# A change to a kernel

A Trainium2 kernel in raw Bass. Each change is traced through the code before it is run; then its result is given, and at the end why.

## The inputs

From the reference program:

~~~python
kernel_name = 'mk_vit_tower_d1_tok_img768_r4_e442e7'
~~~

The reference program's inputs, by name, type and shape:

~~~text
x: float32 [64, 3, 224, 224]
L0_tok_W: float32 [192, 768]
L0_tok_b: float32 [192]
L0_attn_qkv_w: float32 [576, 192]
L0_attn_qkv_b: float32 [576]
L0_attn_ln_g: float32 [192]
L0_attn_ln_b: float32 [192]
L0_ffn_W1: float32 [8, 768, 192]
L0_ffn_b1: float32 [8, 768]
L0_ffn_W2: float32 [8, 192, 768]
L0_ffn_b2: float32 [8, 192]
L0_ffn_Wr1: float32 [192, 192]
L0_ffn_br1: float32 [192]
L0_ffn_Wr2: float32 [8, 192]
L0_ffn_br2: float32 [8]
~~~

## The kernel

This version passes the check below. Parts that the changes do not touch are left out, as marked.

~~~python
from contextlib import ExitStack
import concourse.bass as bass
from concourse import mybir
F32 = mybir.dt.float32
F16 = mybir.dt.float16
BF16 = mybir.dt.bfloat16
U32 = mybir.dt.uint32
I32 = mybir.dt.int32
U16 = mybir.dt.uint16
ALU = mybir.AluOpType
ACT = mybir.ActivationFunctionType
AX = mybir.AxisListType
P = 128
IMAGES = 64
TOKENS = 196
DIM = 192
HI = DIM - P
PATCH_DIM = 768
PCH = PATCH_DIM // P
HEADS = 12
HEAD_DIM = 16
HG = 4
GROUPS = HEADS // HG
ROWS = 2 * HEAD_DIM
HALF = TOKENS // 2
PAIR = 2
PAIRS = IMAGES // PAIR
COLS = PAIR * TOKENS
TILES = PAIR * 2
STEPS = GROUPS * PAIR
ALL_STEPS = PAIRS * STEPS
BETA = 0.2
# ... lines 33 to 38 stand in the diff
W_SCALE = 2.0 ** 10
BODY_PAIRS = 2
BODY_STEPS = BODY_PAIRS * STEPS
BODIES = PAIRS // BODY_PAIRS
DRAIN = 3
EXPERTS = 8
HIDDEN = 768
FCH = HIDDEN // P
# ... lines 47 to 50 left out
T = 512
TJ = T // P
NT = (2 * ROWS_ALL + EXPERTS * (T - 1)) // T
CAP = ROWS_ALL
# ... lines 55 to 57 left out
PACK = 5 * HIDDEN + 2 * FCH * DIM + DIM
# ... lines 59 to 61 left out
MID = 4
GATE_BLOCKS = 3
def wait(eng, sem, value):
    if not isinstance(value, int) or value > 0:
        eng.wait_ge(sem, value)
# ... lines 67 to 71 left out
        self.there = not isinstance(body, int) or 0 <= self.s < ALL_STEPS
# ... lines 73 to 76 left out
        self.first = k % STEPS == 0
        self.before = body + (k // STEPS) // 2
class Pair:
    def __init__(self, body, kk, ahead):
        k = kk // STEPS + ahead
        self.u = body * BODY_PAIRS + k
        self.there = not isinstance(body, int) or 0 <= self.u < PAIRS
        self.q = k % 2
        self.before = body + k // 2
def run_bodies(eng, step):
    step(0, -1)
    for kk in range(BODY_STEPS):
        step(0, kk)
    with eng.Fori(1, BODIES - 1) as body:
        for kk in range(BODY_STEPS):
            step(body, kk)
    for kk in range(BODY_STEPS + DRAIN):
        step(BODIES - 1, kk)
def attention_phase(nc, x_t, w_tok, w_qk_a, w_qk_b, w_v_a, w_v_b, b_tok, b_qk, b_v, ln_cols, row_consts, ident_in,
                    h_dram, att_dram):
    ctx = ExitStack()
    with ctx:
        def sb(name, shape, dt=F32):
            return ctx.enter_context(nc.sbuf_tensor(name, shape, dt))
        def ps(name, shape, dt=F32):
            return ctx.enter_context(nc.psum_tensor(name, shape, dt))
        def sem(name):
            return ctx.enter_context(nc.semaphore(name))
        wtok = sb("wtok", [P, PCH, DIM])
        wtok_h = sb("wtok_h", [P, PCH, DIM], F16)
        wtok_l = sb("wtok_l", [P, PCH, DIM], F16)
        wqk_a = sb("wqk_a", [P, 2 * GROUPS, P])
# ... lines 109 to 125 stand in the diff
        ident = sb("ident", [P, P])
        ident16 = sb("ident16", [P, P], F16)
# ... lines 128 to 141 left out
        xt_a = sb("xt_a", [P, COLS])
        xt_b = sb("xt_b", [P, COLS])
# ... lines 144 to 154 stand in the diff
        row_max = [sb(f"row_max{i}", [HALF, 2, HG]) for i in range(2)]
        max_parts = [sb(f"max_parts{i}", [HALF, 2, P], F16) for i in range(2)]
        probs = [sb(f"probs{i}", [HALF, HG, 2, TOKENS]) for i in range(2)]
# ... lines 158 to 164 left out
        p_bank = [ps(f"p_bank{i}", [P, 512]) for i in range(2)]
# ... lines 166 to 169 left out
        weights_in = sem("weights_in")
        consts_set = sem("consts_set")
# ... lines 172 to 175 left out
        p_ready = [sem(f"p_ready{i}") for i in range(2)]
# ... lines 177 to 186 left out
        x_high = sem("x_high")
        x_split = sem("x_split")
# ... lines 189 to 197 stand in the diff
        max_ready = sem("max_ready")
        max_hi_ready = sem("max_hi_ready")
# ... lines 200 to 202 left out
        t_ready = sem("t_ready")
        probs_ready = sem("probs_ready")
        o_ready = sem("o_ready")
        mixed_ready = sem("mixed_ready")
        back_ready = sem("back_ready")
# ... lines 208 to 244 stand in the diff
                if pr.there:
                    sp.wait_ge(h_ready, 2 * pr.u + 2)
                    sp.dma_start(rows(h_dram, pr), h_buf[:]).then_inc(h_stored, 16)
            def store_att(pr):
                if pr.there:
                    sp.wait_ge(att_ready, (pr.u + 1) * STEPS)
                    sp.dma_start(rows(att_dram, pr), att[pr.q][:]).then_inc(att_stored[pr.q], 16)
            def step(body, kk):
                k = kk % STEPS
                if kk == -1:
# ... lines 255 to 271 stand in the diff
                    store_h(Pair(body, kk, 2))
            run_bodies(sp, step)
            sp.wait_ge(h_stored, 16 * PAIRS)
            for i in range(2):
                sp.wait_ge(att_stored[i], 16 * PAIRS // 2)
        @block.tensor
        def _(pe):
            pe.wait_ge(wtok_split, 2)
# ... lines 280 to 286 stand in the diff
                    out = p_bank[half][0:HALF, c * DIM:(c + 1) * DIM]
                    for f in range(PCH):
                        nc.tensor.matmul(out, x_hi[:, f, tokens], wtok_h[:, f, :], start=(f == 0), stop=False)
                        nc.tensor.matmul(out, x_hi[:, f, tokens], wtok_l[:, f, :], start=False, stop=False)
                        ins = nc.tensor.matmul(out, x_lo[:, f, tokens], wtok_h[:, f, :], start=False,
                                               stop=(f == PCH - 1))
                    if c == 1:
                        ins.then_inc(p_ready[half], 1)
            def claim(pr, n):
                if n < 2:
                    wait(pe, v_ready, PAIR * (pr.u - 1) + n + 1)
# ... lines 298 to 304 stand in the diff
                    if n == 0:
                        pe.wait_ge(xn_ready, pr.u + 1)
                    bank, ready = claim(pr, n)
                    for c in range(TILES):
                        last = nc.tensor.transpose(bank[:, c * HALF:(c + 1) * HALF], xn[:, c, n, :],
                                                   ident[0:HALF, 0:HALF])
                    last.then_inc(ready, 1)
            def project_qk(pr, i):
                if pr.there:
                    if i == 0:
                        pe.wait_ge(x_split, 4 * (pr.u + 1))
                    bank, ready = claim(pr, 2 + i)
                    out = bank[:, 0:COLS]
                    nc.tensor.matmul(out, wqk_ah[:, i, :], x_ah[:], start=True, stop=False)
# ... lines 319 to 329 stand in the diff
                    for c in tiles:
                        t0 = (2 * im + c) * HALF
                        tokens = slice(t0, t0 + HALF)
                        out = p_bank[im][0:HALF, c * DIM:(c + 1) * DIM]
                        nc.tensor.matmul(out, x_ah[:, tokens], wv_ah[:], start=True, stop=False)
# ... lines 335 to 341 stand in the diff
                if st.there:
                    pe.wait_ge(mixed_ready, st.s + 1)
                    pe.wait_ge(max_rows_ready, min(st.s + 3, ALL_STEPS) if isinstance(st.s, int) else st.s + 3)
                    wait(pe, att_ready, st.s)
                    for u in range(2):
                        last = nc.tensor.transpose(m_bank[0:HALF, u * P:(u + 1) * P],
                                                   mixed[st.odd][:, u * HALF:(u + 1) * HALF], ident[:])
                    last.then_inc(back_ready, 1)
# ... lines 350 to 352 left out
            def scores(st, heads):
                if st.there:
                    if st.first and heads[0] == 0:
                        pe.wait_ge(q_stacked, (st.pair + 1) * STACKED)
                        pe.wait_ge(k_stacked, (st.pair + 1) * STACKED)
                    for hh in heads:
                        head = HG * st.group + hh
                        wait(pe, max_ready, HG * st.s + hh - 1)
                        for u in range(2):
                            last = nc.tensor.matmul(s_bank[hh % 2][0:HALF, u, 0:TOKENS],
# ... lines 363 to 365 left out
                        last.then_inc(s_ready, 1)
            def scores_less_max(st, heads):
                if st.there:
                    if heads[0] == 0:
                        pe.wait_ge(max_rows_ready, st.s + 1)
                    for hh in heads:
                        head = HG * st.group + hh
                        wait(pe, probs_ready, HG * st.s + hh - 1)
                        for v in range(2):
                            out = t_bank[hh % 2][0:HALF, v, 0:TOKENS]
                            last = nc.tensor.matmul(out, k_stack[st.q][:, head, head_cols(st, v)],
                                                    q_stack[st.q][:, head, head_cols(st)], start=True, stop=True)
                        last.then_inc(t_ready, 1)
            def mix(st):
                if st.there:
                    pe.wait_ge(probs_ready, HG * (st.s + 1))
                    if st.first:
                        pe.wait_ge(v_ready, PAIR * (st.pair + 1))
                    wait(pe, mixed_ready, st.s)
                    for v in range(2):
                        for hh in range(HG):
                            last = nc.tensor.matmul(o_bank[32 * hh:32 * hh + 32, 0:TOKENS],
                                                    v_buf[st.q][:, 2 * st.image + v, HG * st.group + hh, :],
                                                    probs[st.odd][:, hh, v, :], start=(v == 0), stop=(v == 1))
                    last.then_inc(o_ready, 1)
            def transpose_max(st):
                if st.there:
                    pe.wait_ge(max_parts_ready, st.s + 1)
                    wait(pe, att_ready, st.s - 2)
                    for u in range(2):
                        last = nc.tensor.transpose(max_tr[:, u, 0:HALF], max_parts[st.odd][:, u, :],
                                                   ident16[0:HALF, 0:HALF])
                    last.then_inc(max_tr_ready, 1)
# ... lines 399 to 406 stand in the diff
                    project_v(Pair(body, kk, 1), 0, (0, 1))
                elif k == 4:
                    project_v(Pair(body, kk, 1), 1, (1,))
# ... lines 410 to 428 stand in the diff
                    for half in range(2):
                        for c in range(2):
                            project_patches(pr, half, c)
                    if pr is first:
                        pe.wait_ge(weights_in, 16 * len(LOADS))
                        pe.wait_ge(consts_set, CONSTS)
                    else:
                        project_v(first, 0, (0, 1))
# ... lines 437 to 443 stand in the diff
                if kk == -1:
                    fill_pipeline()
# ... lines 446 to 458 left out
        def _(dve):
            dve.wait_ge(wtok_in, 16)
            nc.vector.tensor_scalar(wtok_h[:], wtok[:], W_SCALE, None, ALU.mult).then_inc(wtok_split, 1)
# ... lines 462 to 464 left out
            def split_patches(pr, tile):
                if pr.there:
                    cols = slice(tile * HALF, (tile + 1) * HALF)
                    dve.wait_ge(x_hi_ready, TILES * pr.u + tile + 1)
                    nc.vector.tensor_tensor(x_lo[:, :, cols], x_buf[pr.q][:, :, cols], x_hi[:, :, cols], ALU.subtract
# ... lines 470 to 475 stand in the diff
            nc.vector.memset(padded[:], 0.0).then_inc(consts_set, 1)
# ... lines 477 to 496 stand in the diff
                        dve.wait_ge(s_ready, HG * st.s + hh + 1)
                        nc.vector.reduce_max(row_max[st.odd][:, :, hh:hh + 1], s_bank[hh % 2][0:HALF, :, 0:TOKENS],
                                             AX.X).then_inc(max_ready, 1)
            def split_maxima(st):
                if st.there:
                    dve.wait_ge(max_ready, HG * (st.s + 1))
                    wait(dve, max_tr_ready, st.s - 1)
                    parts = max_parts[st.odd][:, :, PARTS:STACK].rearrange("p u (h r) -> p u h r", h=HG)
# ... lines 505 to 510 left out
            def normalise(st):
                if st.there:
# ... lines 513 to 516 left out
                    nc.vector.reciprocal(recip[:], back_tr[:, :, :, HEAD_DIM:HEAD_DIM + 1]).then_inc(recip_ready, 1)
# ... lines 518 to 520 left out
                    nc.vector.tensor_tensor(out.rearrange("p u (h d) -> p u h d", h=HG),
                                            back_tr[:, :, :, 0:HEAD_DIM],
                                            recip[:].to_broadcast([HALF, 2, HG, HEAD_DIM]), ALU.mult
# ... lines 524 to 530 stand in the diff
                    h2 = h_buf[:, 2 * half:2 * half + 2, :]
                    nc.vector.scalar_tensor_tensor(
                        h2, p_bank[half][0:HALF, 0:2 * DIM].rearrange("p (c e) -> p c e", c=2), 1.0 / W_SCALE,
                        btok[:].unsqueeze(1).to_broadcast([HALF, 2, DIM]), ALU.mult, ALU.add).then_inc(h_ready, 1)
            def statistics(pr, half):
                if pr.there:
                    dve.wait_ge(h_ready, 2 * pr.u + half + 1)
                    for c in (2 * half, 2 * half + 1):
                        nc.vector.bn_stats(stats[:, c, :], h_buf[:, c, :]).then_inc(stats_ready, 1)
                    if half == 1:
                        dve.wait_ge(stats_ready, TILES * (pr.u + 1))
                        wait(dve, rstd_ready, pr.u)
                        nc.vector.memset(spacer[:], 0.0)
                        for c in range(TILES):
# ... lines 545 to 551 stand in the diff
            def split_low(pr):
                if pr.there:
                    dve.wait_ge(x_high, 2 * (pr.u + 1))
                    nc.vector.tensor_tensor(x_al[:], xt_a[:], x_ah[:], ALU.subtract).then_inc(x_split, 2)
                    nc.vector.tensor_tensor(x_b[HI:P, :], xt_b[HI:P, :], x_b[HI:P, :], ALU.subtract
                                            ).then_inc(x_split, 2)
            def take_v(pr, im):
# ... lines 559 to 578 stand in the diff
                    if pr is second:
# ... lines 580 to 584 left out
                    if pr is second:
                        take_v(first, 0)
                        take_v(first, 1)
# ... lines 588 to 595 stand in the diff
                    fill_pipeline()
                row_maxima(Step(body, kk, 1), (0, 1))
                normalise(Step(body, kk, -2))
                if kk >= 0:
# ... lines 600 to 605 left out
                    elif k == 5:
                        split_low(Pair(body, kk, 2))
# ... lines 608 to 617 stand in the diff
                    elif k == 3:
# ... lines 619 to 624 left out
        def _(act):
            def high_patches(pr, tile):
                if pr.there:
# ... lines 628 to 634 stand in the diff
                high_patches(Pair(0, 0, 0), tile)
            act.wait_ge(weights_in, 16 * len(LOADS))
            for i in range(2):
                for hh in range(HG):
                    nc.scalar.copy(k_stack[i][PARTS:STACK, hh::HG, :],
                                   rowc[PARTS:STACK, 2 + hh:3 + hh].unsqueeze(2).to_broadcast(
                                       [STACK - PARTS, GROUPS, COLS])).then_inc(max_weights_set, 1)
            act.wait_ge(consts_set, CONSTS)
            def exponentials(st, heads):
                if st.there:
                    if heads[0] == 0:
                        wait(act, o_ready, st.s - 1)
                    for hh in heads:
                        act.wait_ge(t_ready, HG * st.s + hh + 1)
                        nc.scalar.activation(probs[st.odd][:, hh], t_bank[hh % 2][0:HALF, :, 0:TOKENS], ACT.Exp
                                             ).then_inc(probs_ready, 1)
            def copy_mixed(st):
                if st.there:
                    act.wait_ge(o_ready, st.s + 1)
                    wait(act, back_ready, st.s - 1)
                    nc.scalar.copy(mixed[st.odd][:], o_bank[:, 0:TOKENS]).then_inc(mixed_ready, 1)
            def copy_max_rows(st):
                if st.there:
                    act.wait_ge(max_tr_ready, st.s + 1)
                    wait(act, t_ready, HG * (st.s - 1))
                    heads = slice(HG * st.group, HG * (st.group + 1))
                    cols = slice(st.image * TOKENS, (st.image + 1) * TOKENS)
                    out = q_stack[st.q][PARTS:STACK, heads, cols].rearrange("p h (u n) -> p h u n", u=2)
                    nc.scalar.copy(out, max_tr[PARTS:STACK, :, 0:HALF].unsqueeze(1)
# ... lines 664 to 670 stand in the diff
            def split_high(pr):
                if pr.there:
                    act.wait_ge(xt_a_ready, pr.u + 1)
                    nc.scalar.copy(x_ah[:], xt_a[:]).then_inc(x_high, 1)
                    act.wait_ge(xt_b_ready, pr.u + 1)
# ... lines 676 to 700 stand in the diff
                    if u == 1:
                        for tile in range(TILES):
# ... lines 703 to 713 stand in the diff
                    fill_pipeline()
# ... lines 715 to 717 left out
                    high_patches(Pair(body, kk, 2), 2 * k)
# ... lines 719 to 743 stand in the diff
            def inverse_deviation(pr):
                if pr.there:
# ... lines 746 to 750 left out
                    nc.gpsimd.tensor_tensor(var_eps[1][:], var_eps[0][:], eps_sq[:], ALU.add).then_inc(var_ready, 1)
# ... lines 752 to 754 left out
            def layernorm(pr):
                if pr.there:
                    pool.wait_ge(h_ready, 2 * (pr.u + 1))
                    nc.gpsimd.tensor_tensor(centred[:], h_buf[:], meanvar[:, :, 0:1].to_broadcast([HALF, TILES, DIM]),
                                            ALU.subtract).then_inc(centred_ready, 1)
# ... lines 760 to 762 left out
                    for n, f0, c0, nf in ((0, 0, 0, P), (1, P, 0, HI), (1, P, HI, HI)):
                        ins = nc.gpsimd.tensor_tensor(xn[:, :, n, c0:c0 + nf], centred[:, :, f0:f0 + nf],
                                                      rstd[:].unsqueeze(2).to_broadcast([HALF, TILES, nf]), ALU.mult)
                    ins.then_inc(xn_ready, 1)
            def split_patches(pr):
                if pr.there:
                    for tile in (2, 3):
                        cols = slice(tile * HALF, (tile + 1) * HALF)
# ... lines 771 to 791 stand in the diff
                    first = Pair(0, 0, 0)
                    split_patches(first)
# ... lines 794 to 813 stand in the diff
            run_bodies(pool, step)
def expert_phase(nc, h_dram, att_dram, w1_a, w1_b, w2, b1, wr1_a, wr1_b, br1, wr2_a, wr2_b, br2, b2, expert_ids,
                 ident_in, packed, slots, total_rows, out):
    ctx = ExitStack()
    with ctx:
        def sb(name, shape, dt=F32):
            return ctx.enter_context(nc.sbuf_tensor(name, shape, dt))
        def ps(name, shape, dt=F32):
            return ctx.enter_context(nc.psum_tensor(name, shape, dt))
        def sem(name):
            return ctx.enter_context(nc.semaphore(name))
# ... lines 825 to 842 left out
        ident = sb("ident2", [P, P])
# ... lines 844 to 847 left out
        before = sb("before", [P, P], BF16)
# ... lines 849 to 933 left out
        consts_set = sem("consts_set2")
# ... lines 935 to 943 left out
        hi_ready = sem("hi_ready2")
        lo_ready = sem("lo_ready2")
# ... lines 946 to 974 left out
        CONSTS = 18
# ... lines 976 to 989 left out
        def _(sp):
# ... lines 991 to 998 left out
            def load_expert(e):
# ... lines 1000 to 1005 left out
                sp.dma_start(stage_m[i][0:HI], w1_b[0:HI, e]).then_inc(stage_in[i], 16)
# ... lines 1007 to 1217 left out
            def take_low(g):
                q = g % 2
                dve.wait_ge(hi_ready, g + 1)
                nc.vector.tensor_tensor(row[g % RING][:, :, DIM:XROW], xn[q][:], row[g % RING][:, :, 0:DIM], ALU.subtract
                                        ).then_inc(lo_ready, 1)
# ... lines 1223 to 1384 left out
            def take_high(g):
                q = g % 2
                act.wait_ge(xn_ready, g + 1)
                wait(act, sent[g % RING], 64 * (g // RING))
                nc.scalar.copy(row[g % RING][:, :, 0:DIM], xn[q][:]).then_inc(hi_ready, 1)
# ... lines 1390 to 1539 left out
    ln_cols = np.stack([g[:P], b[:P], np.tile(g[P:], 2), np.tile(b[P:], 2)], axis=1)
    row_consts = np.zeros((P, 2 + HG), np.float32)
    tilde = np.arange(P) % ROWS >= HEAD_DIM
    row_consts[:, 0] = np.where(tilde, -BETA * SCALE, (1.0 + BETA) * SCALE)
    row_consts[:, 1] = tilde
    for hh in range(HG):
# ... lines 1546 to 1555 left out
        "b_tok": np.tile(np.asarray(L0_tok_b), (HALF, 1)),
        "b_qk": qkv_b[order].T,
        "b_v": np.tile(qkv_b[2 * DIM:], (HALF, 1)),
# ... lines 1559 to 1583 left out
~~~

## The check

Each version is built for the chip and then run in the instruction-level simulator with its race detector on. The run must end, and the outputs must be finite and agree with the reference within bounds. A version can fail by a data race, a semaphore race, a deadlock, NaN or inf, wrong values, a read of memory that it has not written, or a refusal by the build. The simulator fills memory that was never written with NaN and refuses most reads of bytes that still belong to an earlier tile.

## Change 1, to the kernel above

~~~diff
--- before.py
+++ after.py
@@ -33,6 +33,7 @@
 EPS = 1e-5
 SCALE = HEAD_DIM ** -0.5
 PW = TOKENS + 2
+BLOCKS = 3
 PARTS = 3 * ROWS
 STACK = PARTS + 2 * HG
 MAX_SCALE = 64.0
@@ -109,17 +110,19 @@
         wqk_b = sb("wqk_b", [P, 2 * GROUPS, P])
         wv_a = sb("wv_a", [P, DIM])
         wv_b = sb("wv_b", [P, DIM])
-        wqk_ah = sb("wqk_ah", [P, 2 * GROUPS, P], BF16)
-        wqk_al = sb("wqk_al", [P, 2 * GROUPS, P], BF16)
-        wqk_bh = sb("wqk_bh", [P, 2 * GROUPS, P], BF16)
-        wqk_bl = sb("wqk_bl", [HI, 2 * GROUPS, P], BF16)
+        wqk_ah = sb("wqk_ah", [P, BLOCKS, P], BF16)
+        wqk_al = sb("wqk_al", [P, BLOCKS, P], BF16)
+        wqk_bh = sb("wqk_bh", [P, BLOCKS, P], BF16)
+        wqk_bl = sb("wqk_bl", [P, BLOCKS, P], BF16)
         wv_ah = sb("wv_ah", [P, DIM], BF16)
         wv_al = sb("wv_al", [P, DIM], BF16)
         wv_bh = sb("wv_bh", [P, DIM], BF16)
-        wv_bl = sb("wv_bl", [HI, DIM], BF16)
+        wv_bl = sb("wv_bl", [P, DIM], BF16)
         btok = sb("btok", [HALF, DIM])
         bqk = sb("bqk", [P, 2 * GROUPS])
-        bq_scaled = sb("bq_scaled", [P, GROUPS])
+        bqk_scaled = sb("bqk_scaled", [P, BLOCKS])
+        plain_scale = sb("plain_scale", [P, 1])
+        tilde_scale = sb("tilde_scale", [P, 1])
         bv = sb("bv", [HALF, DIM])
         lnc = sb("lnc", [P, 4])
         rowc = sb("rowc", [P, 2 + HG])
@@ -144,11 +147,13 @@
         x_ah = sb("x_ah", [P, COLS], BF16)
         x_al = sb("x_al", [P, COLS], BF16)
         x_b = sb("x_b", [P, COLS], BF16)
-        padded = sb("padded", [P, 2 * GROUPS * PAIR, PW])
-        beside = sb("beside", [P, 2 * GROUPS * PAIR, TOKENS])
-        qk = sb("qk", [P, 2 * GROUPS * PAIR, TOKENS])
-        qk_hi = sb("qk_hi", [P, 2 * GROUPS * PAIR, TOKENS], F16)
-        qk_lo = sb("qk_lo", [P, 2 * GROUPS * PAIR, TOKENS], F16)
+        padded = sb("padded", [P, BLOCKS * PAIR, PW])
+        beside = sb("beside", [P, BLOCKS * PAIR, TOKENS])
+        tilde = sb("tilde", [P, BLOCKS * PAIR, TOKENS])
+        plain_hi = sb("plain_hi", [P, BLOCKS * PAIR, TOKENS], F16)
+        plain_lo = sb("plain_lo", [P, BLOCKS * PAIR, TOKENS], F16)
+        tilde_hi = sb("tilde_hi", [P, BLOCKS * PAIR, TOKENS], F16)
+        tilde_lo = sb("tilde_lo", [P, BLOCKS * PAIR, TOKENS], F16)
         q_stack = [sb(f"q_stack{i}", [STACK, HEADS, PAIR * TOKENS], F16) for i in range(2)]
         k_stack = [sb(f"k_stack{i}", [STACK, HEADS, PAIR * TOKENS], F16) for i in range(2)]
         v_buf = [sb(f"v_buf{i}", [HALF, TILES, HEADS, 32]) for i in range(2)]
@@ -189,9 +194,11 @@
         v_ready = sem("v_ready")
         padded_ready = sem("padded_ready")
         beside_ready = sem("beside_ready")
-        qk_ready = sem("qk_ready")
-        hi_ready = sem("hi_ready")
-        lo_ready = sem("lo_ready")
+        tilde_ready = sem("tilde_ready")
+        plain_hi_ready = sem("plain_hi_ready")
+        tilde_hi_ready = sem("tilde_hi_ready")
+        plain_lo_ready = sem("plain_lo_ready")
+        tilde_lo_ready = sem("tilde_lo_ready")
         q_stacked = sem("q_stacked")
         k_stacked = sem("k_stacked")
         s_ready = sem("s_ready")
@@ -208,37 +215,47 @@
         recip_ready = sem("recip_ready")
         att_ready = sem("att_ready")
         att_stored = [sem(f"att_stored{i}") for i in range(2)]
-        LOADS = [(wqk_a, w_qk_a), (wqk_b, w_qk_b), (wv_a, w_v_a), (wv_b, w_v_b), (btok, b_tok),
-                 (bqk, b_qk), (bv, b_v), (lnc, ln_cols), (rowc, row_consts), (ident, ident_in)]
-        STACKED = 16 * 3 * HG
-        USES = 6
-        def patch_uses(u):
-            return 1 if isinstance(u, int) and u == 0 else USES * u
-        def v_uses(u):
-            return USES * PAIRS if isinstance(u, int) and u == PAIRS - 1 else USES * u + USES + 1
-        CONSTS = 10 + 2 + 8
+        LOADS = [(wqk_a[:], w_qk_a), (wqk_b[:], w_qk_b), (wv_a[:], w_v_a), (wv_b[:], w_v_b), (btok[:], b_tok),
+                 (bv[:], b_v), (lnc[:], ln_cols), (rowc[:], row_consts), (ident[:], ident_in)]
+        for which in range(2):
+            for hh in range(HG):
+                at = which * HI + hh * HEAD_DIM
+                LOADS.append((bqk[at:at + HEAD_DIM], b_qk[hh * ROWS:hh * ROWS + HEAD_DIM]))
+        STACKED = 16 * 3 * HG * 2
+        USES = (5, 4)
+        def patch_uses(u, b):
+            return 1 if isinstance(u, int) and u == 0 else USES[b] * u
+        def v_uses(u, b):
+            return USES[b] * PAIRS if isinstance(u, int) and u == PAIRS - 1 else USES[b] * u + USES[b] + 1
+        SCALES = 4
+        CONSTS = SCALES + 12 + 3 + 12
         block = ctx.enter_context(nc.Block())
         @block.sync
         def _(sp):
             def load_x(pr):
                 if pr.there:
                     if not isinstance(pr.u, int) or pr.u >= 2:
-                        sp.wait_ge(p_ready[1], patch_uses(pr.u - 2))
+                        sp.wait_ge(p_ready[1], patch_uses(pr.u - 2, 1))
                     sp.dma_start(x_buf[pr.q][:], x_t[bass.ds(pr.u, 1)].rearrange("o p c n -> (o p) c n")
                                  ).then_inc(x_in[pr.q], 16)
-            def stack(pr, which):
-                if pr.there:
-                    dst = (q_stack, k_stack)[which][pr.q]
-                    tiles = slice(which * GROUPS * PAIR, (which + 1) * GROUPS * PAIR)
-                    for part, ready, blocks in ((qk_hi, hi_ready, ((0, 2), (0, 1))[which]),
-                                                (qk_lo, lo_ready, ((1,), (2,))[which])):
-                        sp.wait_ge(ready, 2 * pr.u + which + 1)
-                        for r in blocks:
-                            for hh in range(HG):
-                                sp.dma_start(dst[32 * r:32 * r + 32, hh::HG, :],
-                                             part[32 * hh:32 * hh + 32, tiles, :].rearrange(
-                                                 "p (g i) n -> p g (i n)", i=PAIR)
-                                             ).then_inc((q_stacked, k_stacked)[which], 16)
+            def stack(pr, part, ready, uses, half):
+                if pr.there:
+                    sp.wait_ge(ready, pr.u + 1)
+                    for which, r in uses:
+                        dst = (q_stack, k_stack)[which][pr.q]
+                        for hh in range(HG):
+                            at = which * HI + hh * HEAD_DIM
+                            sp.dma_start(dst[32 * r + half * HEAD_DIM:32 * r + (half + 1) * HEAD_DIM, hh::HG, :],
+                                         part[at:at + HEAD_DIM].rearrange("p (g i) n -> p g (i n)", i=PAIR)
+                                         ).then_inc((q_stacked, k_stacked)[which], 16)
+            HIGH_USES = ((0, 0), (0, 2), (1, 0), (1, 1))
+            LOW_USES = ((0, 1), (1, 2))
+            def stack_plain(pr):
+                stack(pr, plain_hi, plain_hi_ready, HIGH_USES, 0)
+                stack(pr, plain_lo, plain_lo_ready, LOW_USES, 0)
+            def stack_tilde(pr):
+                stack(pr, tilde_hi, tilde_hi_ready, HIGH_USES, 1)
+                stack(pr, tilde_lo, tilde_lo_ready, LOW_USES, 1)
             def rows(dram, pr):
                 return dram[bass.ds(pr.u, 1)].rearrange("o c p e -> p (o c) e")
             def store_h(pr):
@@ -255,17 +272,17 @@
                     sp.dma_start(wtok[:], w_tok).then_inc(wtok_in, 16)
                     load_x(Pair(0, 0, 0))
                     for dst, src in LOADS:
-                        sp.dma_start(dst[:], src).then_inc(weights_in, 16)
+                        sp.dma_start(dst, src).then_inc(weights_in, 16)
                     load_x(Pair(0, 0, 1))
                     store_h(Pair(0, 0, 0))
-                    stack(Pair(0, 0, 0), 0)
-                    stack(Pair(0, 0, 0), 1)
+                    stack_plain(Pair(0, 0, 0))
+                    stack_tilde(Pair(0, 0, 0))
                     store_h(Pair(0, 0, 1))
                 elif k == 0:
                     load_x(Pair(body, kk, 2))
                 elif k == 1:
-                    stack(Pair(body, kk, 1), 0)
-                    stack(Pair(body, kk, 1), 1)
+                    stack_plain(Pair(body, kk, 1))
+                    stack_tilde(Pair(body, kk, 1))
                 elif k == 2:
                     store_att(Pair(body, kk, -1))
                 elif k == 4:
@@ -280,7 +297,7 @@
             def project_patches(pr, half, c):
                 if pr.there:
                     if c == 0:
-                        wait(pe, padded_ready, 2 * GROUPS * (pr.u - 1) + 5 + half)
+                        wait(pe, padded_ready, BLOCKS * (pr.u - 1) + (3, 2)[half])
                     tile = 2 * half + c
                     pe.wait_ge(x_lo_ready[half], 2 * pr.u + c + 1)
                     tokens = slice(tile * HALF, (tile + 1) * HALF)
@@ -298,7 +315,7 @@
                 elif n < 4:
                     pe.wait_ge((xt_a_ready, xt_b_ready)[n - 2], pr.u + 1)
                 else:
-                    pe.wait_ge(padded_ready, 2 * GROUPS * pr.u + n - 3)
+                    pe.wait_ge(padded_ready, BLOCKS * pr.u + n - 3)
                 return p_bank[n % 2], p_ready[n % 2]
             def transpose_xn(pr, n):
                 if pr.there:
@@ -319,11 +336,11 @@
                     nc.tensor.matmul(out, wqk_ah[:, i, :], x_al[:], start=False, stop=False)
                     nc.tensor.matmul(out, wqk_al[:, i, :], x_ah[:], start=False, stop=False)
                     nc.tensor.matmul(out, wqk_bh[:, i, :], x_b[:], start=False, stop=False)
-                    nc.tensor.matmul(out, wqk_bl[:, i, :], x_b[0:HI, :], start=False, stop=True).then_inc(ready, 1)
+                    nc.tensor.matmul(out, wqk_bl[:, i, :], x_b[:], start=False, stop=True).then_inc(ready, 1)
             def project_v(pr, im, tiles):
                 if pr.there and tiles[0] == 0:
                     if isinstance(pr.u, int) and pr.u == PAIRS - 1:
-                        pe.wait_ge(padded_ready, 2 * GROUPS * pr.u + 5 + im)
+                        pe.wait_ge(padded_ready, BLOCKS * pr.u + (3, 2)[im])
                     else:
                         pe.wait_ge(h_ready, 2 * (pr.u + 1) + im + 1)
                 if pr.there:
@@ -335,7 +352,7 @@
                         nc.tensor.matmul(out, x_ah[:, tokens], wv_al[:], start=False, stop=False)
                         nc.tensor.matmul(out, x_al[:, tokens], wv_ah[:], start=False, stop=False)
                         nc.tensor.matmul(out, x_b[:, tokens], wv_bh[:], start=False, stop=False)
-                        last = nc.tensor.matmul(out, x_b[0:HI, tokens], wv_bl[:], start=False, stop=True)
+                        last = nc.tensor.matmul(out, x_b[:, tokens], wv_bl[:], start=False, stop=True)
                     if c == 1:
                         last.then_inc(p_ready[im], 1)
             def transpose_back(st):
@@ -399,8 +416,7 @@
             def before_max(body, kk):
                 k = kk % STEPS
                 if k == 0:
-                    project_qk(Pair(body, kk, 1), 3)
-                    project_qk(Pair(body, kk, 1), 4)
+                    project_qk(Pair(body, kk, 1), 2)
                 elif k in (1, 2):
                     project_patches(Pair(body, kk, 2), k - 1, 0)
                 elif k == 3:
@@ -410,19 +426,16 @@
                     transpose_xn(Pair(body, kk, 2), 0)
                 elif k == 5:
                     project_qk(Pair(body, kk, 2), 0)
-                    project_qk(Pair(body, kk, 2), 1)
             def after_max(body, kk):
                 k = kk % STEPS
-                if k == 0:
-                    project_qk(Pair(body, kk, 1), 5)
-                elif k in (1, 2):
+                if k in (1, 2):
                     project_patches(Pair(body, kk, 2), k - 1, 1)
                 elif k == 3:
                     project_v(Pair(body, kk, 1), 1, (0,))
                 elif k == 4:
                     transpose_xn(Pair(body, kk, 2), 1)
                 elif k == 5:
-                    project_qk(Pair(body, kk, 2), 2)
+                    project_qk(Pair(body, kk, 2), 1)
             def fill_pipeline():
                 first, second = Pair(0, 0, 0), Pair(0, 0, 1)
                 for pr in (first, second):
@@ -437,7 +450,7 @@
                         project_v(first, 1, (0, 1))
                     transpose_xn(pr, 0)
                     transpose_xn(pr, 1)
-                    for i in range(2 * GROUPS if pr is first else GROUPS):
+                    for i in range(BLOCKS if pr is first else BLOCKS - 1):
                         project_qk(pr, i)
                 pe.wait_ge(max_weights_set, 2 * HG)
             def step(body, kk):
@@ -470,6 +483,10 @@
                                             ).then_inc(x_lo_ready[0], 1)
             for tile in range(2):
                 split_patches(Pair(0, 0, 0), tile)
+            nc.vector.memset(plain_scale[0:HI], (1.0 + BETA) * SCALE).then_inc(consts_set, 1)
+            nc.vector.memset(plain_scale[HI:P], 1.0).then_inc(consts_set, 1)
+            nc.vector.memset(tilde_scale[0:HI], -BETA / (1.0 + BETA)).then_inc(consts_set, 1)
+            nc.vector.memset(tilde_scale[HI:P], 1.0).then_inc(consts_set, 1)
             for i in range(2):
                 nc.vector.memset(v_buf[i][:], 0.0).then_inc(consts_set, 1)
                 nc.vector.memset(max_parts[i][:], 0.0).then_inc(consts_set, 1)
@@ -477,20 +494,32 @@
             nc.vector.memset(minus_half[:], -0.5).then_inc(consts_set, 1)
             nc.vector.memset(one_eps[:], 1.0 + EPS).then_inc(consts_set, 1)
             nc.vector.memset(eps_sq[:], EPS * EPS).then_inc(consts_set, 1)
-            dve.wait_ge(consts_set, 8)
+            nc.vector.memset(wqk_bl[HI:P], 0.0).then_inc(consts_set, 1)
+            nc.vector.memset(wv_bl[HI:P], 0.0).then_inc(consts_set, 1)
+            dve.wait_ge(consts_set, SCALES + 10)
             for i in range(2):
                 nc.vector.memset(v_buf[i][:, :, :, HEAD_DIM:HEAD_DIM + 1], 1.0).then_inc(consts_set, 1)
             dve.wait_ge(weights_in, 16 * len(LOADS))
-            nc.vector.tensor_scalar(bq_scaled[:], bqk[:, 0:GROUPS], rowc[:, 0:1], None, ALU.mult
+            nc.vector.tensor_scalar(bqk_scaled[0:HI], bqk[0:HI, 0:GROUPS], plain_scale[0:HI, 0:1], None, ALU.mult
                                     ).then_inc(consts_set, 1)
+            nc.vector.tensor_copy(bqk_scaled[HI:P], bqk[HI:P, GROUPS:2 * GROUPS]).then_inc(consts_set, 1)
             nc.vector.tensor_copy(ident16[:], ident[:]).then_inc(consts_set, 1)
-            parts = ((wqk_a, wqk_ah, wqk_al, P), (wqk_b, wqk_bh, wqk_bl, HI), (wv_a, wv_ah, wv_al, P),
-                     (wv_b, wv_bh, wv_bl, HI))
-            for whole, high, low, n in parts:
-                nc.vector.tensor_copy(high[:], whole[:]).then_inc(consts_set, 1)
-            dve.wait_ge(consts_set, CONSTS - 4)
-            for whole, high, low, n in parts:
-                nc.vector.tensor_tensor(low[:], whole[0:n], high[0:n], ALU.subtract).then_inc(consts_set, 1)
+            def single(w):
+                return w.rearrange("p (s g) (h r d) -> p s g h r d", s=2, h=HG, r=2)[:, :, :, :, 0, :]
+            def blocks(w):
+                return w.rearrange("p g (s h d) -> p s g h d", s=2, h=HG)
+            for whole, high in ((wqk_a, wqk_ah), (wqk_b, wqk_bh)):
+                for which in range(2):
+                    nc.vector.tensor_copy(blocks(high[:])[:, which], single(whole[:])[:, which]).then_inc(consts_set, 1)
+            nc.vector.tensor_copy(wv_ah[:], wv_a[:]).then_inc(consts_set, 1)
+            nc.vector.tensor_copy(wv_bh[:], wv_b[:]).then_inc(consts_set, 1)
+            dve.wait_ge(consts_set, CONSTS - 6)
+            for whole, high, low, n in ((wqk_a, wqk_ah, wqk_al, P), (wqk_b, wqk_bh, wqk_bl, HI)):
+                for which in range(2):
+                    nc.vector.tensor_tensor(blocks(low[0:n])[:, which], single(whole[0:n])[:, which],
+                                            blocks(high[0:n])[:, which], ALU.subtract).then_inc(consts_set, 1)
+            nc.vector.tensor_tensor(wv_al[:], wv_a[:], wv_ah[:], ALU.subtract).then_inc(consts_set, 1)
+            nc.vector.tensor_tensor(wv_bl[0:HI], wv_b[0:HI], wv_bh[0:HI], ALU.subtract).then_inc(consts_set, 1)
             def row_maxima(st, heads):
                 if st.there:
                     for hh in heads:
@@ -524,7 +553,7 @@
                                             ).then_inc(att_ready, 1)
             def take_h(pr, half):
                 if pr.there:
-                    dve.wait_ge(p_ready[half], patch_uses(pr.u))
+                    dve.wait_ge(p_ready[half], patch_uses(pr.u, half))
                     if half == 0:
                         wait(dve, h_stored, 16 * pr.u)
                         wait(dve, xn_ready, pr.u)
@@ -545,7 +574,7 @@
                             nc.vector.bn_aggr(meanvar[:, c, :], stats[:, c, :]).then_inc(meanvar_ready, 1)
             def take_xt_a(pr):
                 if pr.there:
-                    dve.wait_ge(p_ready[0], USES * pr.u + 2)
+                    dve.wait_ge(p_ready[0], USES[0] * pr.u + 2)
                     wait(dve, x_split, 4 * pr.u)
                     nc.vector.tensor_scalar(xt_a[:], p_bank[0][:, 0:COLS], lnc[:, 0:1], lnc[:, 1:2], ALU.mult, ALU.add
                                             ).then_inc(xt_a_ready, 1)
@@ -559,20 +588,26 @@
                 if pr.there:
                     if im == 0:
                         wait(dve, o_ready, STEPS * (pr.u - 1))
-                    dve.wait_ge(p_ready[im], v_uses(pr.u))
+                    dve.wait_ge(p_ready[im], v_uses(pr.u, im))
                     out = v_buf[pr.q][:, 2 * im:2 * im + 2, :, 0:HEAD_DIM]
                     nc.vector.tensor_tensor(
                         out, p_bank[im][0:HALF, 0:2 * DIM].rearrange("p (c h d) -> p c h d", c=2, h=HEADS),
                         bv[:].rearrange("p (h d) -> p h d", h=HEADS).unsqueeze(1)
                         .to_broadcast([HALF, 2, HEADS, HEAD_DIM]), ALU.add).then_inc(v_ready, 1)
-            def add_tilde(pr, which):
-                if pr.there:
-                    tiles = slice(which * GROUPS * PAIR, (which + 1) * GROUPS * PAIR)
-                    dve.wait_ge(beside_ready, 2 * pr.u + which + 1)
-                    wait(dve, lo_ready, 2 * pr.u + which - 1)
-                    nc.vector.scalar_tensor_tensor(qk[:, tiles, :], beside[:, tiles, :], rowc[:, 1:2],
-                                                   padded[:, tiles, 1:TOKENS + 1], ALU.mult, ALU.add
-                                                   ).then_inc(qk_ready, 1)
+            def add_tilde(pr):
+                if pr.there:
+                    dve.wait_ge(beside_ready, pr.u + 1)
+                    wait(dve, tilde_hi_ready, pr.u)
+                    nc.vector.tensor_tensor(tilde[:], beside[:], padded[:, :, 1:TOKENS + 1], ALU.add
+                                            ).then_inc(tilde_ready, 1)
+            def take_low_tilde(pr):
+                if pr.there:
+                    wait(dve, t_ready, HG * STEPS * (pr.u - 1))
+                    dve.wait_ge(tilde_hi_ready, pr.u + 1)
+                    wait(dve, q_stacked, STACKED * pr.u)
+                    wait(dve, k_stacked, STACKED * pr.u)
+                    nc.vector.scalar_tensor_tensor(tilde_lo[:], tilde[:], tilde_scale[:, 0:1], tilde_hi[:], ALU.mult,
+                                                   ALU.subtract).then_inc(tilde_lo_ready, 1)
             def fill_pipeline():
                 first, second = Pair(0, 0, 0), Pair(0, 0, 1)
                 for pr in (first, second):
@@ -588,8 +623,8 @@
                     take_xt_a(pr)
                     split_low(pr)
                     if pr is first:
-                        add_tilde(pr, 0)
-                        add_tilde(pr, 1)
+                        add_tilde(pr)
+                        take_low_tilde(pr)
             def step(body, kk):
                 k = kk % STEPS
                 if kk == -1:
@@ -608,10 +643,11 @@
                 row_maxima(Step(body, kk, 1), (2, 3))
                 split_maxima(Step(body, kk, 1))
                 if kk >= 0:
-                    if k in (0, 1):
-                        add_tilde(Pair(body, kk, 1), k)
-                        if k == 0:
-                            split_patches(Pair(body, kk, 2), 0)
+                    if k == 0:
+                        add_tilde(Pair(body, kk, 1))
+                        split_patches(Pair(body, kk, 2), 0)
+                    elif k == 1:
+                        take_low_tilde(Pair(body, kk, 1))
                     elif k == 2:
                         statistics(Pair(body, kk, 2), 0)
                         take_h(Pair(body, kk, 2), 1)
@@ -628,7 +664,7 @@
                     if tile == 0:
                         act.wait_ge(x_in[pr.q], 16 * (pr.before + 1))
                     if not isinstance(pr.u, int) or pr.u > 0:
-                        act.wait_ge(p_ready[tile // 2], patch_uses(pr.u - 1))
+                        act.wait_ge(p_ready[tile // 2], patch_uses(pr.u - 1, tile // 2))
                     cols = slice(tile * HALF, (tile + 1) * HALF)
                     nc.scalar.copy(x_hi[:, :, cols], x_buf[pr.q][:, :, cols]).then_inc(x_hi_ready, 1)
             for tile in range(TILES):
@@ -664,7 +700,7 @@
                                    .to_broadcast([STACK - PARTS, HG, 2, HALF])).then_inc(max_rows_ready, 1)
             def take_xt_b(pr):
                 if pr.there:
-                    act.wait_ge(p_ready[1], USES * pr.u + 2)
+                    act.wait_ge(p_ready[1], USES[1] * pr.u + 2)
                     wait(act, x_split, 4 * pr.u)
                     nc.scalar.activation(xt_b[:], p_bank[1][:, 0:COLS], ACT.Identity, bias=lnc[:, 3:4],
                                          scale=lnc[:, 2:3]).then_inc(xt_b_ready, 1)
@@ -676,25 +712,31 @@
                     nc.scalar.copy(x_b[:], xt_b[:]).then_inc(x_high, 1)
             def take_qk(pr, i):
                 if pr.there:
-                    which, n = i // GROUPS, 2 + i
-                    if i % GROUPS == 0:
-                        wait(act, qk_ready, 2 * pr.u + which - 1)
-                    act.wait_ge(p_ready[n % 2], USES * pr.u + 2 + n // 2)
+                    b = i % 2
+                    if i == 0:
+                        wait(act, tilde_ready, pr.u)
+                        wait(act, plain_lo_ready, pr.u)
+                    act.wait_ge(p_ready[b], USES[b] * pr.u + 3 + i // 2)
                     out = padded[:, PAIR * i:PAIR * (i + 1), 1:TOKENS + 1]
-                    src = p_bank[n % 2][:, 0:COLS].rearrange("p (i n) -> p i n", i=PAIR)
-                    if which == 0:
-                        ins = nc.scalar.activation(out, src, ACT.Identity, bias=bq_scaled[:, i:i + 1],
-                                                   scale=rowc[:, 0:1])
-                    else:
-                        ins = nc.scalar.activation(out, src, ACT.Identity, bias=bqk[:, i:i + 1])
-                    ins.then_inc(padded_ready, 1)
-            def take_high(pr, which):
-                if pr.there:
-                    tiles = slice(which * GROUPS * PAIR, (which + 1) * GROUPS * PAIR)
+                    src = p_bank[b][:, 0:COLS].rearrange("p (i n) -> p i n", i=PAIR)
+                    nc.scalar.activation(out, src, ACT.Identity, bias=bqk_scaled[:, i:i + 1],
+                                         scale=plain_scale[:, 0:1]).then_inc(padded_ready, 1)
+            def take_high_plain(pr):
+                if pr.there:
                     wait(act, t_ready, HG * STEPS * (pr.u - 1))
-                    act.wait_ge(qk_ready, 2 * pr.u + which + 1)
-                    wait(act, (q_stacked, k_stacked)[which], STACKED * pr.u)
-                    nc.scalar.copy(qk_hi[:, tiles, :], qk[:, tiles, :]).then_inc(hi_ready, 1)
+                    act.wait_ge(padded_ready, BLOCKS * (pr.u + 1))
+                    wait(act, q_stacked, STACKED * pr.u)
+                    wait(act, k_stacked, STACKED * pr.u)
+                    nc.scalar.copy(plain_hi[:], padded[:, :, 1:TOKENS + 1]).then_inc(plain_hi_ready, 1)
+            def take_high_tilde(pr):
+                if pr.there:
+                    wait(act, t_ready, HG * STEPS * (pr.u - 1))
+                    act.wait_ge(tilde_ready, pr.u + 1)
+                    wait(act, tilde_lo_ready, pr.u)
+                    wait(act, q_stacked, STACKED * pr.u)
+                    wait(act, k_stacked, STACKED * pr.u)
+                    nc.scalar.activation(tilde_hi[:], tilde[:], ACT.Identity, scale=tilde_scale[:, 0:1]
+                                         ).then_inc(tilde_hi_ready, 1)
             def fill_pipeline():
                 for u in range(2):
                     pr = Pair(0, 0, u)
@@ -703,11 +745,11 @@
                             high_patches(pr, tile)
                     take_xt_b(pr)
                     split_high(pr)
-                    for i in range((2 - u) * GROUPS):
+                    for i in range(BLOCKS - u):
                         take_qk(pr, i)
                     if u == 0:
-                        take_high(pr, 0)
-                        take_high(pr, 1)
+                        take_high_plain(pr)
+                        take_high_tilde(pr)
             def step(body, kk):
                 k = kk % STEPS
                 if kk == -1:
@@ -719,25 +761,22 @@
                 exponentials(Step(body, kk, 0), (2, 3))
                 if kk >= 0:
                     if k == 0:
-                        take_qk(Pair(body, kk, 1), 3)
-                        take_qk(Pair(body, kk, 1), 4)
-                    elif k == 2:
-                        take_high(Pair(body, kk, 1), 1)
+                        take_qk(Pair(body, kk, 1), 2)
+                    elif k == 1:
+                        take_high_tilde(Pair(body, kk, 1))
                     elif k == 5:
                         take_qk(Pair(body, kk, 2), 0)
-                        take_qk(Pair(body, kk, 2), 1)
                 copy_max_rows(Step(body, kk, 1))
                 if kk >= 0:
                     if k == 0:
-                        take_qk(Pair(body, kk, 1), 5)
-                        take_high(Pair(body, kk, 1), 0)
+                        take_high_plain(Pair(body, kk, 1))
                     if k < 2:
                         high_patches(Pair(body, kk, 2), 2 * k + 1)
                     elif k == 4:
                         take_xt_b(Pair(body, kk, 2))
                         split_high(Pair(body, kk, 2))
                     elif k == 5:
-                        take_qk(Pair(body, kk, 2), 2)
+                        take_qk(Pair(body, kk, 2), 1)
             run_bodies(act, step)
         @block.gpsimd
         def _(pool):
@@ -771,21 +810,20 @@
                         pool.wait_ge(x_hi_ready, TILES * pr.u + tile + 1)
                         nc.gpsimd.tensor_tensor(x_lo[:, :, cols], x_buf[pr.q][:, :, cols], x_hi[:, :, cols],
                                                 ALU.subtract).then_inc(x_lo_ready[1], 1)
-            def add_beside(pr, which):
-                if pr.there:
-                    tiles = slice(which * GROUPS * PAIR, (which + 1) * GROUPS * PAIR)
-                    pool.wait_ge(padded_ready, 2 * GROUPS * pr.u + GROUPS * (which + 1))
-                    wait(pool, qk_ready, 2 * pr.u + which - 1)
-                    nc.gpsimd.tensor_tensor(beside[:, tiles, :], padded[:, tiles, 0:TOKENS], padded[:, tiles, 2:PW],
-                                            ALU.add).then_inc(beside_ready, 1)
-            def take_low(pr, which):
-                if pr.there:
-                    tiles = slice(which * GROUPS * PAIR, (which + 1) * GROUPS * PAIR)
+            def add_beside(pr):
+                if pr.there:
+                    pool.wait_ge(padded_ready, BLOCKS * (pr.u + 1))
+                    wait(pool, tilde_ready, pr.u)
+                    nc.gpsimd.tensor_tensor(beside[:], padded[:, :, 0:TOKENS], padded[:, :, 2:PW], ALU.add
+                                            ).then_inc(beside_ready, 1)
+            def take_low_plain(pr):
+                if pr.there:
                     wait(pool, t_ready, HG * STEPS * (pr.u - 1))
-                    pool.wait_ge(hi_ready, 2 * pr.u + which + 1)
-                    wait(pool, (q_stacked, k_stacked)[which], STACKED * pr.u)
-                    nc.gpsimd.tensor_tensor(qk_lo[:, tiles, :], qk[:, tiles, :], qk_hi[:, tiles, :], ALU.subtract
-                                            ).then_inc(lo_ready, 1)
+                    pool.wait_ge(plain_hi_ready, pr.u + 1)
+                    wait(pool, q_stacked, STACKED * pr.u)
+                    wait(pool, k_stacked, STACKED * pr.u)
+                    nc.gpsimd.tensor_tensor(plain_lo[:], padded[:, :, 1:TOKENS + 1], plain_hi[:], ALU.subtract
+                                            ).then_inc(plain_lo_ready, 1)
             def step(body, kk):
                 k = kk % STEPS
                 if kk == -1:
@@ -794,20 +832,16 @@
                     pool.wait_ge(consts_set, CONSTS)
                     inverse_deviation(first)
                     layernorm(first)
-                    add_beside(first, 0)
-                    add_beside(first, 1)
-                    take_low(first, 0)
-                    take_low(first, 1)
+                    add_beside(first)
+                    take_low_plain(first)
                     split_patches(Pair(0, 0, 1))
                     inverse_deviation(Pair(0, 0, 1))
                     layernorm(Pair(0, 0, 1))
                 elif k == 0:
-                    add_beside(Pair(body, kk, 1), 0)
-                    add_beside(Pair(body, kk, 1), 1)
-                    take_low(Pair(body, kk, 1), 0)
+                    add_beside(Pair(body, kk, 1))
+                    take_low_plain(Pair(body, kk, 1))
                 elif k == 1:
                     split_patches(Pair(body, kk, 2))
-                    take_low(Pair(body, kk, 1), 1)
                 elif k == 3:
                     inverse_deviation(Pair(body, kk, 2))
                     layernorm(Pair(body, kk, 2))
~~~

### Trace

1. Hunks in order.
- Constants: `BLOCKS = 3`.
- SBUF: `wqk_*h/l` shrink to 3 blocks, and `wqk_bl`, `wv_bl` grow to 128 partitions. `bqk_scaled`, `plain_scale`, `tilde_scale` are new. `padded`, `beside` halve to 6 tiles. `qk`, `qk_hi`, `qk_lo` become `tilde`, `plain_hi/lo`, `tilde_hi/lo`.
- Semaphores: plain/tilde hi/lo and `tilde_ready` replace `qk_ready`, `hi_ready`, `lo_ready`.
- Sync: 17 loads, `USES = (5, 4)`, `STACKED = 384`, `CONSTS = 31`, new `stack`.
- Tensor: counts in `project_patches`, `claim`, `project_v`; x_b read over 128 partitions; three projections per pair.
- Vector: constants, `add_tilde`, `take_low_tilde`.
- Scalar: `take_qk`, `take_high_plain`, `take_high_tilde`.
- Pool: `add_beside`, `take_low_plain`.

2. Constant count. Before `dve.wait_ge(consts_set, SCALES + 10)`: 4 scales, 4 for v_buf/max_parts, padded, minus_half, one_eps, eps_sq, and two bl memsets = 14, matching. Then ones 16, bqk_scaled twice 18, ident16 19, four wqk highs 23, two wv highs 25. `CONSTS - 6` = 25. Lows add 4 + 2 = 31 = `CONSTS`. The old sum, 8 + 2 + 2 + 4 + 4 = 20, fits its constant too.

3. Weight layout. `single(w)` splits 6 × 128 into s=2, g=3, h=4, r=2, d=16 and takes r=0. `blocks` views 3 × 128 as g, s, h, d. Both give [p, 3, 4, 16] after `[:, which]`, three free dims, the shape class `take_v` already writes. Column of block g is s·64 + h·16 + d, so partitions 0–63 hold q and 64–127 hold k. Do the biases agree? `at = which * HI + hh * HEAD_DIM` takes `b_qk[hh*32 : hh*32+16]`; the eight loads cover 0–127. q rows read columns 0:3, k rows 3:6. They agree. `order` is left out; the old `tilde` mask puts the plain half first in each 32 rows.

4. Value algebra. Old q tilde rows: −βS·(left + self + right), plain (1+β)S·q. New: padded holds (1+β)S·q, tilde sums three columns, and `tilde_scale` −β/(1+β) gives −βS·sum. k has 1.0 in both. The old k tilde rows were beside + self, the same sum. The equality presumes tilde weight rows that repeat the plain ones, which the hidden `order` determines; the removed formula makes sense only so.

5. Do the widened x_b reads meet unwritten bytes? `wqk_bl[HI:P]` and `wv_bl[HI:P]` are zeroed, `[0:HI]` written by the low subtraction. x_b is filled by ACT, then its upper half by DVE; `project_qk` waits `x_split >= 4(u+1)`. Zero times the finite low part adds nothing.

6. Bank counts. Bank 0 on PE in pair 0: patches 1, xn0 2, qk0 3, qk2 4. Then patches(1) 5, v0(0) 6, xn0(1) 7, qk0(1) 8, qk2(1) 9, patches(2) 10. Formulas: patches 5u, v 5u+6, xn 5u+2, `take_qk` 5u+3 and 5u+4. All match. Bank 1: 1, 2, 3, patches(1) 4, v1(0) 5, xn1(1) 6, qk1(1) 7, patches(2) 8. Formulas 4u, 4u+5, 4u+2, 4u+3 match. At u=31: v0 = 160 = 5·32, v1 = 128 = 4·32.

7. Bank reuse. Patches(u) on bank 0 follow qk2(u−1), padded count 3(u−1)+3; bank 1 follows qk1(u−1), 3(u−1)+2. `(3, 2)[half]` gives these. qk2 follows qk0: `BLOCKS * pr.u + n - 3` = 3u+1. The final v waits 3u+3 and 3u+2; other v's wait on h_ready of the next patches. No early overwrite of a bank.

8. Stack DMAs. Per half q has r 0, 2 high and 1 low, k has 0, 1 high and 2 low: 3·4 DMAs, two halves, 24·16 = 384 each. Rows 32r + half·16 over 16 cover 0–95. Source `(g i) n` with i=2 matches `padded[:, 2i:2i+2]`. The r assignment equals the old one.

9. Can a stack buffer be overwritten too soon? plain_hi and tilde_hi wait both q_stacked and k_stacked at 384u; plain_lo and tilde_lo likewise. Engine readers: `take_low_plain` reads plain_hi, and `take_qk(u, 0)` on ACT waited `plain_lo_ready >= u` earlier; tilde_hi waits `tilde_lo_ready`. Destination stacks u−2: all four producers wait `t_ready >= 24(u-1)`. For u=2 that is 24, all six steps of pair 0.

10. Can those q_stacked waits be met by wrong increments? `take_low_plain(u)` may run while pair u's plain_hi DMAs increment. It follows `plain_hi_ready >= u+1`, whose producer already waited for 384u. Thus the threshold is met before any pair-u increment. `take_high_tilde` follows `take_high_plain` on ACT, and `take_low_tilde` follows tilde_hi. PE's wait 384(pair+1) precedes nothing extra, since pair+1's highs need it first.

11. padded reuse. `take_qk(u, 0)` waits `tilde_ready >= u`, which follows beside_ready, and `plain_lo_ready >= u`, which follows plain_hi. All four readers are covered. beside waits tilde_ready. tilde: `add_tilde(u)` waits `tilde_hi_ready >= u`; is the DVE's own `take_low_tilde(u-1)` read ordered? tilde_lo_ready u gates the stack DMAs, those gate `scores` of pair u−1, whose s_ready DVE has consumed in row_maxima by k=0. Ordered through semaphores.

12. Deadlock in the fill. ACT: qk 0–2, plain_hi, then waits tilde_ready 1. Pool: padded 3 → beside. DVE: tilde → ACT tilde_hi → DVE tilde_lo. Pool: plain_hi → plain_lo, then split_patches(1), whose x_hi comes from ACT afterwards. PE patches(1) need padded 3. Second pair's take_qk needs tilde 1 and plain_lo 1. No cycle.

13. Deadlock in steady state, p=2. k=0: PE qk2(3) claims padded 10, produced by take_qk(3,0) at k=5 of p=1. ACT take_qk(3,2) → padded 12 → Pool beside 4 → DVE add_tilde, issued after split_maxima of step 13, so ACT's copy_max_rows is fed. k=1: ACT tilde_hi sits before copy_max_rows, needing tilde_ready 4 from k=0; DVE tilde_lo comes after split_maxima. SP stacks follow. The body of PE's `step` is left out, but the visible dependencies run forward. At p=31 the absent pairs drop out.

14. Operand rules. Vector's two-SBUF-input ops start both inputs in one quadrant (0 or 64), which the Trainium skill's vector page asks for. Pool touches no PSUM. Scalar pointers are fp32 [P,1]. SBUF shrinks: padded, beside and tilde halve, while the hi/lo totals stay equal.

15. Weighing. No count, lifetime or layout fault was found. The riskiest new access is the ACT overwrite of padded by `take_qk(u, 0)` with four readers on three engines; `wait(act, plain_lo_ready, pr.u)` beside the tilde_ready wait closes it. Residual risk lies in the hidden PE step order and row order. The forecast is that the version passes.

Verdict before the run: it passes the check (chance of passing: 88 in 100).

### Result

The version passed the check.

## Why change 1 passed

A near version failed with a data race:

~~~text
RaceCondition: Single-core race (core 0)
READ(wqk_ah) without proper synchronization with prior op WRITE(wqk_ah) which is DVE instruction #24, but this READ is only synchronized with DVE instructions through #23.
Prior Instruction I-3077 : DVE TensorCopy out=[dt.bfloat16@wqk_ah_set:[[384, 128], [1, 64]]] in=[dt.float32@wqk_a_set:[[768, 128], [32, 4], [1, 16]]] 
Current Instruction I-3092 : DVE TensorTensor wait:S[consts_set]>=19 out=[dt.bfloat16@wqk_al_set:[[384, 128], [1, 64]]] in=[dt.float32@wqk_a_set:[[768, 128], [32, 4], [1, 16]], dt.bfloat16@wqk_ah_set:[[384, 128], [1, 64]]] op=AluOpType.subtract 
~~~

From that version to this one:

~~~diff
--- before.py
+++ after.py
@@ -229,5 +229,5 @@
             return USES[b] * PAIRS if isinstance(u, int) and u == PAIRS - 1 else USES[b] * u + USES[b] + 1
         SCALES = 4
-        CONSTS = SCALES + 12 + 3 + 4
+        CONSTS = SCALES + 12 + 3 + 12
         block = ctx.enter_context(nc.Block())
         @block.sync
@@ -511,16 +511,12 @@
             for whole, high in ((wqk_a, wqk_ah), (wqk_b, wqk_bh)):
                 for which in range(2):
-                    for g in range(GROUPS):
-                        ins = nc.vector.tensor_copy(blocks(high[:])[:, which, g], single(whole[:])[:, which, g])
-                ins.then_inc(consts_set, 1)
+                    nc.vector.tensor_copy(blocks(high[:])[:, which], single(whole[:])[:, which]).then_inc(consts_set, 1)
             nc.vector.tensor_copy(wv_ah[:], wv_a[:]).then_inc(consts_set, 1)
             nc.vector.tensor_copy(wv_bh[:], wv_b[:]).then_inc(consts_set, 1)
-            dve.wait_ge(consts_set, CONSTS - 4)
+            dve.wait_ge(consts_set, CONSTS - 6)
             for whole, high, low, n in ((wqk_a, wqk_ah, wqk_al, P), (wqk_b, wqk_bh, wqk_bl, HI)):
                 for which in range(2):
-                    for g in range(GROUPS):
-                        ins = nc.vector.tensor_tensor(blocks(low[0:n])[:, which, g], single(whole[0:n])[:, which, g],
-                                                      blocks(high[0:n])[:, which, g], ALU.subtract)
-                ins.then_inc(consts_set, 1)
+                    nc.vector.tensor_tensor(blocks(low[0:n])[:, which], single(whole[0:n])[:, which],
+                                            blocks(high[0:n])[:, which], ALU.subtract).then_inc(consts_set, 1)
             nc.vector.tensor_tensor(wv_al[:], wv_a[:], wv_ah[:], ALU.subtract).then_inc(consts_set, 1)
             nc.vector.tensor_tensor(wv_bl[0:HI], wv_b[0:HI], wv_bh[0:HI], ALU.subtract).then_inc(consts_set, 1)
~~~

The riskiest place is the weight setup on the Vector engine: each low part subtracts a high part copied just before. The skill's Vector page says its DRAIN does not make a same-engine read-after-write safe, so the semaphore value must cover the writers.

`dve.wait_ge(consts_set, CONSTS - 6)` waits for 25. Increments reach 19 at `ident16`, 23 after the four wqk copies and 25 after `wv_ah` and `wv_bh`. The six low increments end at `CONSTS` = 31.

In the near version `CONSTS` was 23 and the wait was for 19, the message's `consts_set>=19`. Its highs gave only 2 + 2 increments and its lows 2 + 2, so the true total was 27. The value 19 was met at `ident16`. The printed increments fit the message: 2 for `wtok_split` (one line left out), 2 `split_patches` and 19 constants make DVE instruction #23, and #24 is the first `wqk_ah` write, unordered with the subtraction.

The difference also gives every copy its own increment. The message shows the short wait; whether one increment per weight with the right total would pass is not run.

On a chip. No chip run of this version is shown, and a pass in the simulator leaves that open.

The trace in hindsight. The forecast was right. Step 2 decided it: it recounted 14, 19, 25 and 31 against both waits, exactly the count the near version missed. The closing step ranked the `padded` overwrite as riskiest, and its waits do hold. Steps 3 and 4 rested on the hidden `order`, and step 13 on the left-out body of PE's `step`. The pass settles both for the simulator: the values agree with the reference and no deadlock occurs.

To carry over. When setup instructions are split or merged and share one counting semaphore, recount the increments up to each wait, and check that the wait value is at least the count reached at the last producer it must cover.
